# A change to a kernel

A Trainium2 kernel in raw Bass. Each change is traced through the code before it is run; then its result is given, and at the end why.

## The inputs

From the reference program:

~~~python
kernel_name = 'mk_gnn_ffn_d1_gnn_r8_0ea2b2'
~~~

The reference program's inputs, by name, type and shape:

~~~text
x: float32 [1250, 512]
src: int32 [20000]
dst: int32 [20000]
edge_attr_128: float32 [20000, 128]
L0_gnn_W1: float32 [512, 640]
L0_gnn_b1: float32 [512]
L0_gnn_W2: float32 [512, 512]
L0_gnn_b2: float32 [512]
L0_gnn_W_ih: float32 [1536, 512]
L0_gnn_W_hh: float32 [1536, 512]
L0_gnn_b_ih: float32 [1536]
L0_gnn_b_hh: float32 [1536]
L0_gnn_gamma: float32 [512]
L0_gnn_beta: float32 [512]
L0_gnn_run_mean: float32 [512]
L0_gnn_run_var: float32 [512]
L0_ffn_router_w1: float32 [128, 512]
L0_ffn_router_b1: float32 [128]
L0_ffn_router_w2: float32 [8, 128]
L0_ffn_router_b2: float32 [8]
L0_ffn_norm_s_w: float32 [512]
L0_ffn_norm_s_b: float32 [512]
L0_ffn_norm_t_w: float32 [512]
L0_ffn_norm_t_b: float32 [512]
L0_ffn_sp_in_w: float32 [4, 1536, 512]
L0_ffn_sp_in_b: float32 [4, 1536]
L0_ffn_sp_out_w: float32 [4, 512, 512]
L0_ffn_sp_out_b: float32 [4, 512]
L0_ffn_tq_w: float32 [4, 512, 512]
L0_ffn_tq_b: float32 [4, 512]
L0_ffn_tk_w: float32 [4, 512, 512]
L0_ffn_tk_b: float32 [4, 512]
L0_ffn_tv_w: float32 [4, 512, 512]
L0_ffn_tv_b: float32 [4, 512]
L0_ffn_tp_w: float32 [4, 512, 512]
L0_ffn_tp_b: float32 [4, 512]
L0_ffn_cross_in_w: float32 [1536, 512]
L0_ffn_cross_in_b: float32 [1536]
L0_ffn_cross_out_w: float32 [512, 512]
L0_ffn_cross_out_b: float32 [512]
L0_ffn_norm_mlp_w: float32 [512]
L0_ffn_norm_mlp_b: float32 [512]
L0_ffn_mlp_w1: float32 [2048, 512]
L0_ffn_mlp_b1: float32 [2048]
L0_ffn_mlp_w2: float32 [512, 2048]
L0_ffn_mlp_b2: float32 [512]
~~~

## The kernel

This version passes the check below. Parts that the changes do not touch are left out, as marked.

~~~python
from contextlib import ExitStack
import numpy as np
import concourse.bass as bass
from concourse import mybir
F32 = mybir.dt.float32
F16 = mybir.dt.float16
I32 = mybir.dt.int32
U32 = mybir.dt.uint32
ALU = mybir.AluOpType
ACT = mybir.ActivationFunctionType
AX = mybir.AxisListType
N = 1250
E = 20000
D = 512
ED = 128
P = 125
NT = N // P
ET = E // P
GE = 4
NG = ET // GE
GW = GE * P
KD = D // 128
H = 8
HD = D // H
FF = 4 * D
CH = [(0, 500), (500, 500), (1000, 250)]
PB = 2 * P
NC = len(CH)
SG = 64.0
SF = 16.0
EPS = 1e-5
QK_SCALE = HD ** -0.5
MASKED = -60000.0
MASK_GAIN = 2048.0
R32, R16 = 3, 5
AHEAD = 3
PAGE = 5160
EXPERTS = 4
VEC = {}
# ... lines 40 to 43 left out
NV = sum(n for _, n in VEC.values())
ROW = {"b1": 0, "b2": 1, "cv": 2, "cout": 3, "m2": 4}
def program(nc, a, out):
    ctx = ExitStack()
    with ctx:
        def sb(name, shape, dt):
            return ctx.enter_context(nc.sbuf_tensor(name, shape, dt))
        def sem(name):
            return ctx.enter_context(nc.semaphore(name))
        bank = [ctx.enter_context(nc.psum_tensor(f"bank{i}", [128, 512], F32)) for i in range(8)]
        pages = sb("pages", [128, 7 * PAGE], F32)
        page = [None] + [pages[:, i * PAGE:(i + 1) * PAGE] for i in range(7)]
        wide = [pages[:, 2 * s * PAGE:2 * s * PAGE + 8 * N].bitcast(F16).rearrange("p (k n) -> p k n", k=FF // 128)
                for s in range(2)]
        slots = sb("slots", [128, 4, 2, KD, D], F16)
        stage = sb("stage", [128, 4, D], F32)
        scratch = sb("scratch", [128, 2560], F32)
        t32 = scratch[:, 0:1536].rearrange("p (c n) -> p c n", c=NC)
        rowst = scratch[:, 1536:2560].rearrange("p (c n) -> p c n", c=2)
        eah = scratch[:, 0:500].bitcast(F16).rearrange("p (c n) -> p c n", c=2)
        eal = scratch[:, 500:1000].bitcast(F16).rearrange("p (c n) -> p c n", c=2)
        ident = sb("ident", [128, 128], F32)
        gain16 = sb("gain16", [128, 128], F16)
        ones32 = sb("ones32", [P, 1], F32)
        ones16 = sb("ones16", [P, 1], F16)
        blockdiag = sb("blockdiag", [NT, NT, P], F16)
        turns = sb("turns", [128, 1250], F32)
        srcs = turns[0:P, 512:512 + ET].bitcast(I32)
        dstf = turns[0:P, 672:672 + ET]
        win = turns[0:1, 832:832 + 4 * NG].bitcast(I32)
        rw1 = turns[:, 0:512].rearrange("p (k n) -> p k n", k=KD)
        oraw = turns[0:HD + 1, 0:1000].rearrange("p (c n) -> p c n", c=2)
        node_id = sb("node_id", [P, N], F16)
        idx_ring = sb("idx_ring", [P, 2, GE], I32)
        cnt = sb("cnt", [P, NT], F32)
        vec = sb("vec", [128, NV], F32)
        vsp = sb("vsp", [128, 12], F32)
        vtp = sb("vtp", [128, 12], F32)
        rowb = sb("rowb", [P, D], F32)
        stats = sb("stats", [P, NT, 6], F32)
        mv = sb("mv", [P, NT, 2], F32)
        rstd = sb("rstd", [P, NT], F32)
        bsum = sb("bsum", [128, 12], F32)
        bns = sb("bns", [128, 2, KD], F32)
        mxs = sb("mxs", [P, 2, NT, NC], F32)
        mx = sb("mx", [P, 2, NT], F32)
        rinv = sb("rinv", [P, 4], F32)
        onorm = sb("onorm", [128, 500], F32)
# ... lines 92 to 96 left out
        def vcol(name, i=0, n=1):
            at = VEC[name][0] + i
            return vec[:, bass.ds(at, n)]
        def rows(p):
            return page[p][0:P, 0:NT * D].rearrange("p (t d) -> p t d", t=NT)
        def cols(p):
            return page[p][:, 0:KD * N].rearrange("p (k n) -> p k n", k=KD)
        def split(p):
            return page[p][:, 0:KD * N].bitcast(F16).rearrange("p (s k n) -> p s k n", s=2, k=KD)
        def exps32(x, v, w):
            at = v % R32 * 500
            return page[x["p"]][0:P, at:at + w]
        def exps16(x, v, w, part):
            at = R32 * 500 + (2 * (v % R16) + part) * 250
            return page[x["p"]][0:P, at:at + 250].bitcast(F16)[:, 0:w]
        def values(x):
            return page[x["v"]][0:P, 0:NT * H * 129 // 2].bitcast(F16)
        def hidden(s, m, i, n0, w):
            return pages[:, 2 * s * PAGE:2 * s * PAGE + 8 * N].bitcast(F16)[:, bass.ds((4 * m + i) * N + n0, w)]
# ... lines 116 to 132 left out
        proj_d = nc.dram_tensor("proj_d", (N, D), F32, kind="Internal").ap()
        x1_d = nc.dram_tensor("x1_d", (P, NT * D), F32, kind="Internal").ap()
        xl_d = nc.dram_tensor("xl_d", (P, NT * D), F32, kind="Internal").ap()
        xt_d = nc.dram_tensor("xt_d", (128, KD * N), F32, kind="Internal").ap()
        win_d = nc.dram_tensor("win_d", (NG, 4), I32, kind="Internal").ap()
# ... lines 138 to 193 left out
        m_all = sem("m_all")
        m_t = sem("m_t")
        m_sh = sem("m_sh")
# ... lines 197 to 201 left out
        o_den = sem("o_den")
        o_rec = sem("o_rec")
# ... lines 204 to 210 left out
        F_TILES, T_TILES, LOWS = {}, {}, {}
# ... lines 212 to 231 left out
        def since(v, units, ring):
            return ring if v >= ring else v + units - max(w for w in range(units) if w % ring == v)
        def f_read(name):
            return F_TILES[name][1] + NC
        def f_split(name):
            return LOWS[name][1] + NC
        def t_read(name):
            return T_TILES[name][1] + 2
        UNITS = [("w1a", "w1T", None, 0, 0, KD, SG, "P"), ("w1b", "w1T", None, D, 0, 1, SG, "aggT"),
# ... lines 241 to 253 left out
        UNIT = {u[0]: i for i, u in enumerate(UNITS)}
        SLOT = {u[0]: i % 4 for i, u in enumerate(UNITS)}
        BEFORE = {u[0]: UNITS[i - 4][7] if i >= 4 else None for i, u in enumerate(UNITS)}
        SLOT.update(down0=4, down1=5, down2=SLOT["up0"], down3=SLOT["up1"])
        BEFORE.update(down0="co", down1="co", down2="up0", down3="up1")
        extra = page[7][:, 0:2 * KD * D].bitcast(F16).rearrange("p (u s k n) -> p u s k n", u=2, s=2, k=KD)
        def slot(name):
            i = SLOT[name]
            return slots[:, i] if i < 4 else extra[:, i - 4]
        CHUNKS = [(i, k) for i, u in enumerate(UNITS) for k in range(u[5])]
        SPLIT_AT = {}
        for n, (i, k) in enumerate(CHUNKS):
            SPLIT_AT[UNITS[i][0]] = n + 1
        FIRST_AFTER_EDGES = CHUNKS.index((UNIT["hhr"], 0))
        ATT = [dict(n="s", q=7, k=3, ring=2, v=6, o=4, p=1, causal=False),
# ... lines 269 to 285 left out
        def maximum_units(causal):
            if causal:
                return [[(t, k0, min(w, (t + 1) * P - k0), 0, (t + 1) * P - k0 <= w)]
                        for t in range(NT) for k0, w in CH if k0 < (t + 1) * P]
            return ([[(t, k0, w, 0, False)] for t in range(NT) for k0, w in CH[0:2]]
                    + [[(t + r, CH[2][0], PB, r * PB, False) for r in range(2)] for t in range(0, NT, 2)])
# ... lines 292 to 303 left out
        ATT_END = [dict(u=x["u0"] + len(x["units"]) * H, a=x["a0"] + len(x["maxima"]) * H, b=x["b0"] + NC * H)
                   for x in ATT]
        E_BANKS = (0, 1, 6, 7)
        S_BANKS, M_BANKS, O_BANKS = (0, 1, 7), (2, 5), (3, 4)
        def due(x, u, after, head, before):
            nu = len(x["units"])
            for e, c in sorted(x["ends"].items()):
                if e + after == u:
                    yield head, c
                elif e + after - nu == u and before:
                    yield before, c
        def head_loop(engine, body):
            body((0, 0, 0), None, (1, 0, 1))
            with engine.Fori(0, H // 2 - 1) as i:
                body((2 * i + 1, i, 1), (2 * i, i, 0), (2 * i + 2, i + 1, 0))
                body((2 * i + 2, i + 1, 0), (2 * i + 1, i, 1), (2 * i + 3, i + 1, 1))
            body((H - 1, H // 2 - 1, 1), (H - 2, H // 2 - 1, 0), None)
        def tail(x, steps):
            nu = len(x["units"])
            for u in range(nu, nu + 6):
                for after, step in steps:
                    for hd, c in due(x, u, after, (H - 1, H // 2 - 1, 1), None):
                        step(hd, c)
        def operands(x, par):
            return [page[x["ring"]][:, 0:KD * N].bitcast(F16)[:, (4 * par + j) * N:(4 * par + j + 1) * N]
                    for j in range(4)]
        block = ctx.enter_context(nc.Block())
        @block.sync
        def _(sp):
# ... lines 333 to 338 left out
            sp.dma_start(grp_i, a["dst_g"]).then_inc(in_ld, 16)
            sp.dma_start(rowb[:], a["rowv"][0:1, :].to_broadcast([P, D])).then_inc(row_ld, 16)
            def load_weights(first, last, pick):
                for n in range(first, last):
                    i, k = CHUNKS[n]
# ... lines 344 to 353 left out
            def load_operands(x, i, par):
                k_both, k_high, q_high, q_low = operands(x, par)
                def part(src, hi_lo):
                    return page[src][64 * par:64 * par + 64, 0:KD * N].bitcast(F16)[:, bass.ds(i * N + hi_lo * KD * N, N)]
                for dst, src in ((k_both[0:64, :], part(x["k"], 0)), (k_both[64:128, :], part(x["k"], 1)),
                                 (q_high[0:64, :], part(x["q"], 0)), (q_high[64:128, :], part(x["q"], 0))):
                    sp.dma_start(dst, src).then_inc(big_ld[par], 16)
                for dst, src in ((k_high[0:64, :], part(x["k"], 0)), (q_low[0:64, :], part(x["q"], 1))):
                    sp.dma_start(dst, src).then_inc(small_ld[par], 16)
            def attention_operands(a):
                x, nu = ATT[a], len(ATT[a]["units"])
                sp.wait_ge(f_lo, f_split(x["n"] + "k"))
                sp.wait_ge(f_act, f_read(x["n"] + "k"))
                if a == 0:
                    sp.wait_ge(sp_io, 48)
                load_operands(x, 0, 0)
                def head(hd, before, after):
                    if after:
                        sp.wait_ge(s_sc, x["u0"] + hd[0] * nu + 1)
                        load_operands(x, *after[1:])
                head_loop(sp, head)
# ... lines 375 to 391 left out
            sp.wait_ge(f_mm, F_TILES["aggT"][1])
            sp.dma_start(b2f, a["rowv"][ROW["b2"]:ROW["b2"] + 1, :].to_broadcast([NT, D])).then_inc(b2_ld, 16)
            sp.dma_start(rw1, a["rw1T"].rearrange("(k p) n -> p k n", p=128)).then_inc(rw_ld, 16)
            sp.dma_start(rw2[:], a["rw2T"]).then_inc(rw_ld, 16)
# ... lines 396 to 403 left out
            sp.wait_ge(t_ev, t_read("P"))
            sp.dma_start(rowb[:], a["svrow"][bass.ds(ps, 1), :].to_broadcast([P, D])).then_inc(row_ld, 16)
            at = {name: CHUNKS.index((UNIT[name], 0)) for name in ("so", "tv", "to", "cv", "co", "up0", "up1")}
            load_weights(split_s, at["so"], pick)
            attention_operands(0)
            load_weights(at["so"], at["tv"], pick)
            sp.wait_ge(t_ev, t_read("sv"))
            sp.dma_start(rowb[:], a["tvrow"][bass.ds(pt, 1), :].to_broadcast([P, D])).then_inc(row_ld, 16)
            load_weights(at["tv"], at["to"], pick)
            attention_operands(1)
            load_weights(at["to"], at["cv"], pick)
            sp.wait_ge(t_ev, t_read("tv"))
            sp.dma_start(rowb[:], a["rowv"][ROW["cv"]:ROW["cv"] + 1, :].to_broadcast([P, D])).then_inc(row_ld, 16)
            load_weights(at["cv"], at["co"], pick)
            attention_operands(2)
            load_weights(at["co"], at["up0"], pick)
            sp.wait_ge(t_ev, t_read("cv"))
            sp.dma_start(rowb[:], a["rowv"][ROW["cout"]:ROW["cout"] + 1, :].to_broadcast([P, D])).then_inc(row_ld, 16)
            load_weights(at["up0"], at["up1"], pick)
            sp.wait_ge(y_st, 1)
            sp.dma_start(rowb[:], a["rowv"][ROW["m2"]:ROW["m2"] + 1, :].to_broadcast([P, D])).then_inc(row_ld, 16)
            load_weights(at["up1"], len(CHUNKS), pick)
            for j in range(NT):
# ... lines 427 to 430 left out
        def _(pool):
            pool.memset(ident[:], 0.0).then_inc(pool_c, 1)
            pool.memset(blockdiag[:], 0.0).then_inc(pool_c, 1)
            pool.memset(tri, 1.0).then_inc(pool_c, 1)
            pool.iota(node_id[:], pattern=[[1, N]], base=0, channel_multiplier=0,
# ... lines 436 to 441 left out
            for o in range(2):
                pool.affine_select(out=tri[:, o, :], in_=tri[:, o, :], compare_op=ALU.is_ge, fill=0.0,
                                   base=-1 - o, pattern=[[1, NG]], channel_multiplier=-1).then_inc(pool_c, 1)
            def split_weights(first, last):
                for n in range(first, last):
                    i, k = CHUNKS[n]
# ... lines 448 to 456 left out
                    pool.tensor_scalar(stage[:, n % 4, :], stage[:, n % 4, :], scale, 1.0,
                                       ALU.mult, ALU.mult).then_inc(w_sc, 1)
                    pool.wait_ge(w_sc, n + 1)
                    pool.tensor_copy(slot(name)[:, 0, k, :], stage[:, n % 4, :]).then_inc(w_hi, 1)
# ... lines 461 to 488 left out
        def _(pe):
# ... lines 490 to 504 left out
            def f_transpose(name, src, start_waits):
                for s, v in start_waits:
                    pe.wait_ge(s, v)
                g0 = F_TILES[name][0]
                for k in range(KD):
                    for c, (n0, w) in enumerate(CH):
                        pe.wait_ge(f_act, g0 + k * NC + c + 1)
                        for q in range(w // P):
                            mm = pe.transpose(bank[c][:, q * P:(q + 1) * P],
                                              rows(src)[:, n0 // P + q, k * 128:(k + 1) * 128], ident[0:P, 0:P])
                        mm.then_inc(f_mm, 1)
# ... lines 516 to 528 left out
            def of(p):
                return lambda s, k, n: split(p)[:, s, k, n]
# ... lines 531 to 541 left out
            def group(n0, s):
                pe.wait_ge(ea_lo, n0 + 1 + 2)
                for q in range(GE):
                    pe.wait_ge(e_sum, n0 * GE + q - GE + 1 + 2 * GE)
                    for m, (x, wt) in enumerate(((eah, 0), (eah, 1), (eal, 0))):
                        mm = pe.matmul(bank[E_BANKS[q]][0:P, :], x[:, s, q * P:(q + 1) * P],
                                       slot("w1b")[:, wt, 0, :], start=(m == 0), stop=(m == 2))
                    mm.then_inc(e_mm, 1)
# ... lines 550 to 572 left out
            pe.wait_ge(agg_done, 1)
            pe.transpose(bank[7][0:NT, 0:P], cnt[:], ident[0:P, 0:P]).then_inc(c_mt, 1)
            f_transpose("aggT", 5, [])
            pe.wait_ge(f_lo, f_split("aggT"))
# ... lines 577 to 607 left out
            for j in range(NT):
                pe.wait_ge(t_ev, t0 + j + 1)
                for k in range(KD):
                    mm = pe.transpose(bank[3 + j % 2][0:P, k * 128:(k + 1) * 128], cols(2)[:, k, j * P:(j + 1) * P], ident[:])
                mm.then_inc(t_mm, 1)
            for j in range(NT):
                pe.wait_ge(ln_tile, j + 1)
                for k in range(KD):
                    mm = pe.matmul(bank[7][:, k:k + 1], rows(2)[:, j, k * 128:(k + 1) * 128], ones32[:],
                                   start=(j == 0 and k == 0), stop=(j == NT - 1), skip_group_check=True)
            mm.then_inc(r_mm, 1)
            pe.wait_ge(r_act, 1)
# ... lines 620 to 627 left out
            def queries_keys(at, x):
                n = at["n"]
                pe.wait_ge(w_split, SPLIT_AT[n + "k" if n == "c" else n + "q"])
                pe.wait_ge(f_lo, f_split({"s": "xn", "t": "cq", "c": "to"}[n]))
                if n != "c":
                    f_gemm(n + "q", [(n + "q", x)], [])
                f_gemm(n + "k", [(n + "k", x)], [])
            def attention(a, x, source):
# ... lines 636 to 638 left out
                def maxima(h, par, e):
                    k_both, _, q_high, _ = operands(x, par)
                    n = x["a0"] + h * nm + e
                    b = bank[M_BANKS[(par * nm + e) % 2]]
                    pe.wait_ge(a_mx, n - 2 + 1 + 2)
                    todo = []
                    for t, k0, w, at, diagonal in x["maxima"][e]:
                        todo.append((b[0:P, at:at + w], q_high[0:HD, t * P:(t + 1) * P], k_both[0:HD, k0:k0 + w]))
                        if diagonal:
                            todo.append((b[0:P, at + w - P:at + w], gain16[0:P, 0:P], mask_t))
# ... lines 649 to 651 left out
                def scores(h, par, u):
                    k_both, k_high, q_high, q_low = operands(x, par)
                    (c, pieces), v = units[u], par * nu + u
                    n = x["u0"] + h * nu + u
# ... lines 656 to 658 left out
                    for s, n0, w, at, diagonal in pieces:
                        t0 = CH[c][0] + n0
                        todo.append((b[0:P, at:at + w], k_both[:, s * P:(s + 1) * P], q_high[:, t0:t0 + w]))
                        todo.append((b[0:P, at:at + w], k_high[0:HD + NT, s * P:(s + 1) * P], q_low[0:HD + NT, t0:t0 + w]))
                        if diagonal:
                            todo.append((b[0:P, at:at + P], gain16[0:P, 0:P], mask_s))
# ... lines 665 to 667 left out
                def weigh(h, par, u):
                    (c, pieces), v = units[u], par * nu + u
                    n = x["u0"] + h * nu + u
                    o = bank[O_BANKS[(par * NC + c) % 2]]
                    if u in firsts:
                        pe.wait_ge(o_raw, x["b0"] + NC * h + c - 2 + 1 + 2)
                    pe.wait_ge(s_plo, n + 1 + R32)
                    todo = []
                    for s, n0, w, at, _ in pieces:
                        highs = vals[:, bass.ds(s * H * 129 + h * 129, HD + 1)]
                        lows = vals[:, bass.ds(s * H * 129 + h * 129 + HD + 1, HD)]
                        todo.append((o[0:HD + 1, n0:n0 + w], highs, exps16(x, v, 500, 0)[:, at:at + w]))
                        todo.append((o[0:HD + 1, n0:n0 + w], highs, exps16(x, v, 500, 1)[:, at:at + w]))
                        todo.append((o[0:HD, n0:n0 + w], lows, exps16(x, v, 500, 0)[:, at:at + w]))
                    for m, (o_, l, r) in enumerate(todo):
                        mm = pe.matmul(o_, l, r, start=(u in firsts and m == 0),
                                       stop=(u in x["ends"] and m == len(todo) - 1), skip_group_check=True)
                    mm.then_inc(s_pv, 1)
                def big_loaded(i, par):
                    pe.wait_ge(big_ld[par], 64 * (4 * a + 1) + 64 * i)
                def small_loaded(i, par):
                    pe.wait_ge(small_ld[par], 32 * (4 * a + 1) + 32 * i)
                    pe.wait_ge(m_sh, 2 * (x["h0"] + 2 * i + par) + 2)
                def turn(h, par):
                    pe.wait_ge(m_all, x["h0"] + h + 1)
                    pe.transpose(bank[6][0:NT, 0:P], mx[:, par, :], ident[0:P, 0:P]).then_inc(m_t, 1)
                def turn_sums(hd, c):
                    n = x["b0"] + NC * hd[0] + c
                    pe.wait_ge(o_raw, n + 1 + 2)
                    pe.wait_ge(o_norm, n - 1 + 1 + 1)
                    for j in range(CH[c][1] // P):
                        mm = pe.matmul(bank[6][0:P, 504 + j:505 + j],
                                       oraw[HD:HD + 1, (hd[2] * NC + c) % 2, j * P:(j + 1) * P],
                                       ident[HD:HD + 1, HD:HD + 1], start=(j == 0), stop=(j == CH[c][1] // P - 1),
                                       skip_group_check=True)
                    mm.then_inc(o_den, 1)
                def spread(hd, c):
                    pe.wait_ge(o_rec, x["b0"] + NC * hd[0] + c + 1)
                    for j in range(CH[c][1] // P):
                        mm = pe.matmul(bank[6][HD:128, j * P:(j + 1) * P], rinv[:, j:j + 1].to_broadcast([P, HD]),
                                       ident[0:P, 0:P], start=(j == 0), stop=(j == CH[c][1] // P - 1),
                                       skip_group_check=True)
                    mm.then_inc(o_bc, 1)
                def head(hd, before, after):
                    h, _, par = hd
                    for u in range(nu):
                        if u + AHEAD < nu:
                            scores(h, par, u + AHEAD)
                        elif after:
                            if u + AHEAD == nu:
                                small_loaded(*after[1:])
                            scores(after[0], after[2], u + AHEAD - nu)
                        if after:
                            for e in x["early"][u]:
                                if e == 0:
                                    big_loaded(*after[1:])
                                maxima(after[0], after[2], e)
                        weigh(h, par, u)
                        for one in due(x, u, 2, hd, before):
                            spread(*one)
                        for one in due(x, u, 1, hd, before):
                            turn_sums(*one)
                        if after and u == nu - 5:
                            turn(after[0], after[2])
                t0 = T_TILES[x["n"] + "v"][0]
                pe.wait_ge(w_split, SPLIT_AT[x["n"] + "v"])
                for j in range(NT):
                    pe.wait_ge(t_ev, t0 + j + 1)
                    for k in range(KD):
                        for m, (p, r) in enumerate(((0, 0), (0, 1), (1, 0))):
                            mm = pe.matmul(bank[3 + j % 2][0:P, :], split(source)[:, p, k, j * P:(j + 1) * P],
                                           slot(x["n"] + "v")[:, r, k, :], start=(k == 0 and m == 0),
                                           stop=(k == KD - 1 and m == 2))
                    mm.then_inc(t_mm, 1)
                    for e in x["first"][j]:
# ... lines 743 to 755 left out
            def attention_over(k):
                return [(o_ev, ATT_END[k]["b"] + 2), (s_exp, ATT_END[k]["u"] + 3), (a_mx, ATT_END[k]["a"] + 2)]
# ... lines 758 to 774 left out
        def _(act):
            def f_tile(name, i, c, w, t_dst, hi_dst, func, scale, bias):
                g, lw = F_TILES[name][0] + i * NC + c, LOWS[name][0] + i * NC + c
                act.wait_ge(f_mm, g + 1)
                act.wait_ge(f_lo, lw + 1)
                act.activation(t_dst, bank[c][:, 0:w], func, bias=bias, scale=scale)
                act.activation(hi_dst, bank[c][:, 0:w], func, bias=bias, scale=scale).then_inc(f_act, 1)
            def f_evac(name, dst, scale, bias, func=ACT.Identity):
                with act.Fori(0, KD) as i:
                    for c, (n0, w) in enumerate(CH):
                        f_tile(name, i, c, w, t32[:, c, 0:w], dst(0, i, n0, w), func, scale, bias(i))
            def page_of(p):
                return lambda s, i, n0, w: page[p][:, 0:KD * N].bitcast(F16)[:, bass.ds(i * N + s * KD * N + n0, w)]
            def layer_norm_sd(k):
                act.wait_ge(ln_var, k)
                act.activation(rstd[:], rstd[:], ACT.Sqrt).then_inc(ln_sd, 1)
            def vecs(name):
                return lambda i: vcol(name, i)
# ... lines 793 to 800 left out
            def attributes(n0, s):
                act.wait_ge(ea_ld[s], 16 * ((n0 - s) // 2 + 1) if isinstance(n0, int) else n0[1])
                n0 = n0 if isinstance(n0, int) else n0[0]
                if not isinstance(n0, int) or n0:
                    act.wait_ge(e_mm, n0 * GE)
                act.activation(eah[:, s, :], eas[:, s, :], ACT.Copy).then_inc(ea_hi, 1)
            def relus(n0, s):
                behind = act.value_load(win[:, bass.ds(n0 * 4 + 3, 1)], min_val=NT, max_val=NG * NT + NT)
                act.wait_ge(s_mm, behind)
                for q in range(GE):
                    n = n0 * GE + q
                    act.wait_ge(e_sum, n + 1 + 2 * GE)
                    act.activation(relu[:, s * GE + q, 0, :], esum[:, q % 2, :], ACT.Relu).then_inc(e_hi, 1)
# ... lines 814 to 825 left out
            for gate, p, b in (("r", 6, 0), ("z", 7, KD)):
                with act.Fori(0, KD) as i:
                    for c, (n0, w) in enumerate(CH):
                        act.wait_ge(f_mm, F_TILES[gate][0] + i * NC + c + 1)
                        act.activation(page[p][:, bass.ds(i * N + n0, w)], bank[c][:, 0:w], ACT.Sigmoid,
                                       bias=bsum[:, bass.ds(i + b, 1)], scale=1.0 / SG).then_inc(f_act, 1)
            with act.Fori(0, KD) as i:
                for c, (n0, w) in enumerate(CH):
                    act.wait_ge(n_hr, i * NC + c + 1)
                    act.activation(page[4][:, bass.ds(i * N + n0, w)], t32[:, c, 0:w], ACT.Tanh,
                                   bias=vcol("b_ih", i + 2 * KD), scale=1.0 / SG).then_inc(f_act, 1)
            act.wait_ge(t_ev, t_read("x1"))
            act.dma_start(x1_d, page[1][0:P, 0:NT * D]).then_inc(sp_io, 16)
# ... lines 839 to 842 left out
            act.wait_ge(r_mm, 1)
            act.activation(rs[:, 0:KD], bank[7][:, 0:KD], ACT.Copy, scale=1.0 / N).then_inc(r_act, 1)
            act.wait_ge(r_mm, 2)
            act.activation(rs[:, 4:5], bank[7][:, 8:9], ACT.Gelu, bias=vcol("rb1")).then_inc(r_act, 1)
# ... lines 847 to 852 left out
            act.dma_start(xt_d, page[6][:, 0:KD * N]).then_inc(sp_io, 16)
            def value_highs(x, a):
                t0 = T_TILES[x["n"] + "v"][0]
                with act.Fori(0, NT // 2) as i:
                    for b in range(2):
                        act.wait_ge(t_ev, t0 + 2 * i + b + 1 + 2)
                        act.activation(
                            values(x)[:, bass.ds((2 * i + b) * H * 129, H * 129)].rearrange(
                                "p (h c) -> p h c", h=H)[:, :, 0:HD],
                            rowst[0:P, b, :].rearrange("p (h c) -> p h c", h=H), ACT.Copy).then_inc(v_hi, 1)
            def exponentials(x):
                nu = len(x["units"])
                def exps(h, par, u):
                    n, v = x["u0"] + h * nu + u, par * nu + u
                    w = sum(piece[2] for piece in x["units"][u][1])
                    b = bank[S_BANKS[v % 3]]
                    act.wait_ge(s_sc, n + 1)
                    act.wait_ge(s_plo, n - since(v, 2 * nu, R32) + 1 + R32)
                    act.activation(exps32(x, v, w), b[0:P, 0:w], ACT.Exp, scale=QK_SCALE)
                    act.wait_ge(s_pv, n - since(v, 2 * nu, R16) + 1 + R16)
                    act.activation(exps16(x, v, w, 0), b[0:P, 0:w], ACT.Exp, scale=QK_SCALE).then_inc(s_exp, 1)
                def outputs(hd, c):
                    n, at = x["b0"] + NC * hd[0] + c, (hd[2] * NC + c) % 2
                    u = [e for e in x["ends"] if x["ends"][e] == c][0]
                    act.wait_ge(s_pv, x["u0"] + hd[0] * nu + u + 1 + R16)
                    act.wait_ge(o_norm, n - 2 + 1 + 1)
                    act.activation(oraw[:, at, 0:CH[c][1]], bank[O_BANKS[at]][0:HD + 1, 0:CH[c][1]],
                                   ACT.Copy).then_inc(o_raw, 1)
                def output_high(hd, c):
                    n, (n0, w) = x["b0"] + NC * hd[0] + c, CH[c]
                    at = slice(64 * hd[2], 64 * hd[2] + 64)
                    act.wait_ge(o_norm, n + 1 + 1)
                    act.activation(page[x["o"]][at, 0:KD * N].bitcast(F16)[:, bass.ds(hd[1] * N + n0, w)],
                                   onorm[at, 0:w], ACT.Copy).then_inc(o_hi, 1)
                def head(hd, before, after):
                    for u in range(nu):
                        if u + 2 < nu:
                            exps(hd[0], hd[2], u + 2)
                        elif after:
                            exps(after[0], after[2], u + 2 - nu)
                        for one in due(x, u, 0, hd, before):
                            outputs(*one)
                        for one in due(x, u, 4, hd, before):
                            output_high(*one)
                for u in range(2):
                    exps(0, 0, u)
                head_loop(act, head)
                tail(x, [(4, output_high)])
            x = ATT[0]
            act.wait_ge(eb_ld, 32)
            f_evac("sq", page_of(7), 1.0 / SF, lambda i: vsp[:, bass.ds(i, 1)])
            f_evac("sk", page_of(3), 1.0 / SF, lambda i: vsp[:, bass.ds(i + KD, 1)])
            act.wait_ge(sp_io, 48)
            value_highs(x, 0)
            exponentials(x)
            f_evac("so", page_of(1), 1.0 / SF, lambda i: vsp[:, bass.ds(i + 2 * KD, 1)])
            f_evac("cq", page_of(2), 1.0 / SF, vecs("cq_b"))
            x = ATT[1]
            f_evac("tq", page_of(1), 1.0 / SF, lambda i: vtp[:, bass.ds(i, 1)])
            f_evac("tk", page_of(6), 1.0 / SF, lambda i: vtp[:, bass.ds(i + KD, 1)])
            value_highs(x, 1)
            exponentials(x)
            act.wait_ge(small_ld[1], 32 * 8)
            act.dma_start(page[1][:, 0:KD * N], xt_d).then_inc(back, 16)
            with act.Fori(0, KD) as i:
                for c, (n0, w) in enumerate(CH):
# ... lines 919 to 939 left out
        def _(dve):
# ... lines 941 to 943 left out
            def link(ins):
                chain.k += 1
                ins.then_inc(link_s, 1)
                dve.wait_ge(link_s, chain.start + chain.k)
            def row_stats(j, src):
                return dve.bn_stats(stats[:, j, :], rows(src)[:, j, :])
            def layer_norm(k, src, dst, have_stats=False, tile_out=None):
                if not have_stats:
                    for j in range(NT):
                        last = row_stats(j, src)
                    link(last)
                for j in range(NT):
                    last = dve.bn_aggr(mv[:, j, :], stats[:, j, :])
                link(last)
                dve.tensor_scalar(rstd[:], mv[:, :, 1], EPS, None, ALU.add).then_inc(ln_var, 1)
                dve.wait_ge(ln_sd, k)
                link(dve.reciprocal(rstd[:], rstd[:]))
                for j in range(NT):
                    last = dve.tensor_scalar(rows(dst)[:, j, :], rows(src)[:, j, :], mv[:, j, 0:1], rstd[:, j:j + 1],
                                             ALU.subtract, ALU.mult)
                    if tile_out:
                        last.then_inc(ln_tile, 1)
                        tile_out(j)
                if tile_out:
                    dve.wait_ge(ln_tile, NT)
                else:
                    last.then_inc(ln_out, 1)
                    dve.wait_ge(ln_out, k - 1 if k > 1 else k)
            def low(name, i, c, w, t_src, hi_src, lo_dst):
                dve.wait_ge(f_act, F_TILES[name][0] + i * NC + c + 1 + NC)
                dve.tensor_tensor(lo_dst, t_src, hi_src, ALU.subtract).then_inc(f_lo, 1)
            def page_of(p):
                return lambda s, i, n0, w: page[p][:, 0:KD * N].bitcast(F16)[:, bass.ds(i * N + s * KD * N + n0, w)]
            def f_lows(name, dst):
                with dve.Fori(0, KD) as i:
                    for c, (n0, w) in enumerate(CH):
                        low(name, i, c, w, t32[:, c, 0:w], dst(0, i, n0, w), dst(1, i, n0, w))
            dve.memset(ones16[:], 1.0)
            dve.memset(ones32[:], 1.0)
            dve.memset(rows(5), 0.0)
            dve.memset(lg[:], -3e38)
            link(dve.memset(cnt[:], 0.0))
            dve.wait_ge(pool_c, 8)
            dve.tensor_scalar(gain16[:], ident[:], MASK_GAIN, None, ALU.mult).then_inc(dve_c, 1)
            dve.wait_ge(in_ld, 64)
            dve.tensor_tensor(bsum[:, 0:8], vec[:, VEC["b_ih"][0]:VEC["b_ih"][0] + 8],
                              vec[:, VEC["b_hh"][0]:VEC["b_hh"][0] + 8], ALU.add)
            dve.tensor_scalar(bsum[:, 8:12], vec[:, VEC["b_hh"][0] + 8:VEC["b_hh"][0] + 12], SG, None, ALU.mult)
            v0 = VEC["gamma"][0]
            dve.tensor_scalar(bns[:, 0, :], vec[:, v0 + 12:v0 + 16], EPS, None, ALU.add)
            dve.wait_ge(x_ld, 16 * NT)
            layer_norm(1, 1, 6)
            for k in range(KD):
                for c, (n0, w) in enumerate(CH):
                    low("hT", k, c, w, cols(2)[:, k, n0:n0 + w], split(3)[:, 0, k, n0:n0 + w],
                        split(3)[:, 1, k, n0:n0 + w])
            dve.tensor_copy(dstf, dsts)
            link(dve.tensor_copy(grp_f, grp_i))
            dve.tensor_reduce(gw[:, 0:1], grp_f, AX.X, ALU.min)
            link(dve.tensor_reduce(gw[:, 1:2], grp_f, AX.X, ALU.max))
            edges_of_tiles = node_id[0:NG, P:N:P]
            for q in range(2):
                last = dve.tensor_scalar(gw[:, 2 + 9 * q:11 + 9 * q], edges_of_tiles, gw[:, q:q + 1], None, ALU.is_le)
            link(last)
            for q in range(2):
                last = dve.tensor_reduce(gw[:, 21 + q:22 + q], gw[:, 2 + 9 * q:11 + 9 * q], AX.X, ALU.add)
            link(last)
            link(dve.tensor_scalar(gw[:, 23:24], gw[:, 22:23], 1.0, None, ALU.add))
            dve.tensor_tensor(gw[:, 20:21], gw[:, 23:24], gw[:, 21:22], ALU.subtract).then_inc(win_s, 1)
            dve.wait_ge(win_s, 2)
            dve.tensor_copy(gwi[:, 0:1], gw[:, 21:22])
            dve.tensor_copy(gwi[:, 1:2], gw[:, 23:24])
            link(dve.tensor_scalar(gw[:, 24:26], bank[7][0:NG, 0:2], float(NT), None, ALU.add))
            link(dve.tensor_tensor(gw[:, 24:25], gw[:, 24:25], gw[:, 21:22], ALU.subtract))
            dve.tensor_copy(gwi[:, 2:4], gw[:, 24:26]).then_inc(win_s, 1)
            dve.wait_ge(row_ld, 16)
            t0 = T_TILES["P"][0]
            with dve.Fori(0, NT // 2) as i:
                for b in range(2):
                    dve.wait_ge(t_mm, t0 + 2 * i + b + 1)
                    dve.wait_ge(p_st[b], 16 * i + 16)
                    dve.scalar_tensor_tensor(out=rowst[0:P, b, :], in0=bank[3 + b][0:P, :], scalar=1.0 / SG,
                                             in1=rowb[:], op0=ALU.mult, op1=ALU.add).then_inc(t_ev, 1)
            def tiles(n0, s, gath_done):
                def relu_low(q):
                    dve.wait_ge(e_hi, n0 * GE + q + 1 + 2)
                    dve.scalar_tensor_tensor(out=relu[:, s * GE + q, 1, :], in0=esum[:, q % 2, :], scalar=0.0,
                                             in1=relu[:, s * GE + q, 0, :], op0=ALU.max,
                                             op1=ALU.subtract).then_inc(e_lo, 1)
                for q in range(GE):
# ... lines 1034 to 1037 left out
                    dve.scalar_tensor_tensor(out=esum[:, q % 2, :], in0=bank[E_BANKS[q]][0:P, :], scalar=1.0 / SG,
                                             in1=gath[:, s * GE + q, :], op0=ALU.mult, op1=ALU.add).then_inc(e_sum, 1)
                    dve.tensor_scalar(onehot[:, s * GE + q, :], node_id[:], dstf[:, bass.ds(n, 1)], None, ALU.is_equal)
                    if q >= 1:
                        relu_low(q - 1)
                relu_low(GE - 1)
            def windows(n0):
                first, end, number = (dve.value_load(win[:, bass.ds(n0 * 4 + c, 1)], min_val=lo, max_val=hi)
                                      for c, lo, hi in ((0, 0, NT - 1), (1, 1, NT), (2, 1, NG * NT + NT)))
                with dve.Fori(first, end) as j:
                    dve.wait_ge(s_mm, number + j + 1)
                    dve.wait_ge(s_add, number + j)
                    dve.tensor_tensor(page[5][0:P, bass.ds(j * D, D)], page[5][0:P, bass.ds(j * D, D)],
                                      bank[2][0:P, :], ALU.add)
                    dve.tensor_tensor(cnt[:, bass.ds(j, 1)], cnt[:, bass.ds(j, 1)], bank[5][0:P, 0:1],
                                      ALU.add).then_inc(s_add, 1)
# ... lines 1054 to 1067 left out
            link(dve.tensor_tensor(cntb.rearrange("p (a b) -> p a b", a=NT),
                                   bank[7][0:NT, 0:P].unsqueeze(1).to_broadcast([NT, NT, P]), blockdiag[:], ALU.mult))
            link(dve.tensor_scalar(b2f, b2f, SG, None, ALU.mult))
            dve.tensor_copy(cnth[:, 0, :], cntb)
            link(dve.tensor_copy(b2h[:, 0, :], b2f))
# ... lines 1073 to 1079 left out
            def new_front(i, c, n0, w):
                dve.wait_ge(f_mm, F_TILES["n"][0] + i * NC + c + 1)
                r = page[6][:, bass.ds(i * N + n0, w)]
                link(dve.scalar_tensor_tensor(out=t32[:, c, 0:w], in0=bank[5 + c][:, 0:w],
                                              scalar=bsum[:, bass.ds(i + 8, 1)], in1=r, op0=ALU.add, op1=ALU.mult))
                dve.tensor_tensor(t32[:, c, 0:w], t32[:, c, 0:w], bank[c][:, 0:w], ALU.add).then_inc(n_hr, 1)
            def new_back(i):
                n, h, d, z = (page[p][:, bass.ds(i * N, N)] for p in (4, 2, 6, 7))
                dve.wait_ge(f_act, F_TILES["n"][0] + (i + 1) * NC + NC)
                link(dve.tensor_tensor(d, h, n, ALU.subtract))
                link(dve.tensor_tensor(d, d, z, ALU.mult))
                link(dve.tensor_tensor(d, d, n, ALU.add))
                link(dve.tensor_scalar(d, d, bns[:, 0, bass.ds(i, 1)], bns[:, 1, bass.ds(i, 1)], ALU.mult, ALU.add))
                dve.tensor_tensor(h, h, d, ALU.add).then_inc(n_new, 1)
            base = chain.start + chain.k
# ... lines 1095 to 1108 left out
            for j in range(NT + 1):
# ... lines 1110 to 1112 left out
                if j:
                    dve.wait_ge(t_ev, t0 + j + 2)
                    last = row_stats(j - 1, 1)
            link(last)
            def next_stats(j):
                if j:
                    dve.wait_ge(ln_tile, j)
                    row_stats(j - 1, 2)
# ... lines 1121 to 1136 left out
            def values_out(x, a, maxima):
                t0 = T_TILES[x["n"] + "v"][0]
                dve.wait_ge(row_ld, 16 * (a + 2))
                dve.memset(values(x).rearrange("p (s c) -> p s c", c=129)[:, :, HD:HD + 1], 1.0)
                for par in range(2):
                    last = dve.memset(operands(x, par)[1][HD:HD + NT, :], 1.0 / QK_SCALE)
                last.then_inc(eight, 1)
                for j in range(NT):
                    dve.wait_ge(t_mm, t0 + j + 1)
                    dve.wait_ge(v_lo, a * NT + j - 2 + 1 + 1 if j >= 2 else a * NT + 1)
                    dve.scalar_tensor_tensor(out=rowst[0:P, j % 2, :], in0=bank[3 + j % 2][0:P, :], scalar=1.0 / SF,
                                             in1=rowb[:], op0=ALU.mult, op1=ALU.add).then_inc(t_ev, 1)
                    for e in x["first"][j]:
                        maxima(0, 0, e)
                    v = values(x)[:, j * H * 129:(j + 1) * H * 129].rearrange("p (h c) -> p h c", h=H)
                    dve.wait_ge(v_hi, a * NT + j + 1)
                    dve.wait_ge(t_ev, t0 + j + 1 + 2)
                    dve.tensor_tensor(v[:, :, HD + 1:2 * HD + 1], rowst[0:P, j % 2, :].rearrange("p (h c) -> p h c", h=H),
                                      v[:, :, 0:HD], ALU.subtract).then_inc(v_lo, 1)
            def attention(x, a):
                units, nu, nm = x["units"], len(x["units"]), len(x["maxima"])
                def prob_low(h, par, u):
                    n, v = x["u0"] + h * nu + u, par * nu + u
                    w = sum(piece[2] for piece in units[u][1])
                    dve.wait_ge(s_exp, n + 1 + 3)
                    dve.tensor_tensor(exps16(x, v, w, 1), exps32(x, v, w), exps16(x, v, w, 0),
                                      ALU.subtract).then_inc(s_plo, 1)
                def maxima(h, par, e):
                    pieces = x["maxima"][e]
                    t, k0, w, _, _ = pieces[0]
                    b = bank[M_BANKS[(par * nm + e) % 2]]
                    dve.wait_ge(a_mm, x["a0"] + h * nm + e + 1)
                    dve.tensor_reduce(mxs[:, par, t:t + len(pieces), k0 // 500],
                                      b[0:P, 0:len(pieces) * w].rearrange("p (a n) -> p a n", a=len(pieces)), AX.X,
                                      ALU.max).then_inc(a_mx, 1)
                def all_maxima(h, par):
                    dve.wait_ge(a_mx, x["a0"] + h * nm + nm + 2)
                    dve.tensor_reduce(mx[:, par, :], mxs[:, par, :, :], AX.X, ALU.max).then_inc(m_all, 1)
                def shifts(h, par, half):
                    t = slice(half * NT // 2, (half + 1) * NT // 2)
                    dve.wait_ge(m_t, x["h0"] + h + 1)
                    dve.scalar_tensor_tensor(
                        out=operands(x, par)[3][HD:HD + NT, :].rearrange("p (a b) -> p a b", a=NT)[:, t, :],
                        in0=bank[6][0:NT, 0:P].unsqueeze(1).to_broadcast([NT, NT // 2, P]), scalar=-QK_SCALE,
                        in1=blockdiag[:, t, :], op0=ALU.mult, op1=ALU.mult).then_inc(m_sh, 1)
                def invert(hd, c):
                    n = x["b0"] + NC * hd[0] + c
                    dve.wait_ge(o_den, n + 1)
                    dve.reciprocal(rinv[:, 0:CH[c][1] // P], bank[6][0:P, 504:504 + CH[c][1] // P]).then_inc(o_rec, 1)
                def normalise(hd, c):
                    n, w = x["b0"] + NC * hd[0] + c, CH[c][1]
                    at = slice(64 * hd[2], 64 * hd[2] + 64)
                    dve.wait_ge(o_bc, n + 1)
                    dve.wait_ge(o_ev, n - 1 + 1 + 2)
                    dve.tensor_tensor(onorm[at, 0:w], bank[6][HD:128, 0:w], oraw[0:HD, (hd[2] * NC + c) % 2, 0:w],
                                      ALU.mult).then_inc(o_norm, 1)
                def output_low(hd, c):
                    n, (n0, w) = x["b0"] + NC * hd[0] + c, CH[c]
                    at = slice(64 * hd[2], 64 * hd[2] + 64)
                    hi, lo = (page[x["o"]][at, 0:KD * N].bitcast(F16)[:, bass.ds(hd[1] * N + (p * KD * N + n0), w)]
                              for p in range(2))
                    dve.wait_ge(o_hi, n + 1)
                    dve.tensor_tensor(lo, onorm[at, 0:w], hi, ALU.subtract).then_inc(o_ev, 1)
                def head(hd, before, after):
                    h, _, par = hd
                    for u in range(nu):
                        for one in due(x, u, 2, hd, before):
                            invert(*one)
                        if u + 1 < nu:
                            prob_low(h, par, u + 1)
                        elif after:
                            prob_low(after[0], after[2], 0)
                        if after:
                            for e in x["early"][u]:
                                maxima(after[0], after[2], e)
                            if u == nu - 6:
                                all_maxima(after[0], after[2])
                        for one in due(x, u, 5, hd, before):
                            output_low(*one)
                        for one in due(x, u, 3, hd, before):
                            normalise(*one)
                        if after and u in (nu - 5, nu - 4):
                            shifts(after[0], after[2], u - (nu - 5))
                link(dve.memset(mxs[:], -3e38))
                values_out(x, a, maxima)
                all_maxima(0, 0)
                for half in range(2):
                    shifts(0, 0, half)
                prob_low(0, 0, 0)
                head_loop(dve, head)
                tail(x, [(2, invert), (3, normalise), (5, output_low)])
            f_lows("sq", page_of(7))
            f_lows("sk", page_of(3))
            dve.wait_ge(sp_io, 48)
            attention(ATT[0], 0)
            f_lows("so", page_of(1))
            f_lows("cq", page_of(2))
            f_lows("tq", page_of(1))
            f_lows("tk", page_of(6))
            attention(ATT[1], 1)
            dve.wait_ge(back, 16)
            g0, l0 = F_TILES["to"][0], LOWS["to"][0]
            with dve.Fori(0, KD) as i:
                for c, (n0, w) in enumerate(CH):
                    dve.wait_ge(f_mm, g0 + i * NC + c + 1)
                    dve.wait_ge(f_lo, l0 + i * NC + c + 1)
                    dve.scalar_tensor_tensor(out=t32[:, c, 0:w], in0=bank[c][:, 0:w], scalar=1.0 / SF,
                                             in1=page[1][:, bass.ds(i * N + n0, w)], op0=ALU.mult,
                                             op1=ALU.add).then_inc(to_sum, 1)
                for c, (n0, w) in enumerate(CH):
# ... lines 1247 to 1254 left out
            for j in range(NT):
                last = dve.tensor_tensor(rows(5)[:, j, :], rows(5)[:, j, :], rowb[:], ALU.add)
            last.then_inc(y_st, 1)
            dve.wait_ge(y_st, 1)
            t0 = T_TILES["co"][0]
            with dve.Fori(0, NT // 2) as i:
                for b in range(2):
                    dve.wait_ge(t_mm, t0 + 2 * i + b + 1)
                    y = page[5][0:P, bass.ds((2 * i + b) * D, D)]
                    dve.scalar_tensor_tensor(out=y, in0=bank[3 + b][0:P, :], scalar=1.0 / SF, in1=y, op0=ALU.mult,
                                             op1=ALU.add).then_inc(t_ev, 1)
                for b in range(2):
                    dve.wait_ge(t_ev, t0 + 2 * i + b + 1 + 2)
                    last = dve.bn_stats(stats[:].rearrange("p t s -> p (t s)")[:, bass.ds((2 * i + b) * 6, 6)],
                                        page[5][0:P, bass.ds((2 * i + b) * D, D)])
                last.then_inc(co_stats, 1)
            dve.wait_ge(co_stats, NT // 2)
            layer_norm(4, 5, 3, True)
# ... lines 1273 to 1278 left out
            for j in range(NT):
                last = dve.tensor_tensor(rows(5)[:, j, :], rows(5)[:, j, :], rowb[:], ALU.add)
            last.then_inc(xs_done, 1)
            dve.wait_ge(xs_done, 1)
            for m in range(4):
                f_lows(f"up{m}", lambda s, i, n0, w: hidden(s, m, i, n0, w))
            t0 = T_TILES["down"][0]
            with dve.Fori(0, NT // 2) as i:
                for b in range(2):
                    dve.wait_ge(t_mm, t0 + 2 * i + b + 1)
                    y = page[5][0:P, bass.ds((2 * i + b) * D, D)]
                    dve.scalar_tensor_tensor(out=y, in0=bank[3 + b][0:P, :], scalar=1.0 / SF, in1=y, op0=ALU.mult,
                                             op1=ALU.add).then_inc(t_ev, 1)
def kernel(**inputs):
# ... lines 1293 to 1297 left out
    def fm(x):
        return x.reshape(-1, 128).T
    def fm4(x):
        return x.reshape(x.shape[0], -1, 128).transpose(0, 2, 1)
# ... lines 1302 to 1326 left out
    a = {k: nc.dram_tensor("in_" + k, x.shape, mybir.dt.from_np(x.dtype), kind="ExternalInput").ap()
         for k, x in arrays.items()}
    out = nc.dram_tensor("out", (N, D), F32, kind="ExternalOutput").ap()
# ... lines 1330 to 1334 left out
~~~

## The check

Each version is built for the chip and then run in the instruction-level simulator with its race detector on. The run must end, and the outputs must be finite and agree with the reference within bounds. A version can fail by a data race, a semaphore race, a deadlock, NaN or inf, wrong values, a read of memory that it has not written, or a refusal by the build. The simulator fills memory that was never written with NaN and refuses most reads of bytes that still belong to an earlier tile. The race detector takes semaphore waits and drains, with what follows from them, as order. Queue order serves between TensorE's matmuls and transposes, except in the row-tile case below; on another engine it does not order a compute instruction's write after an earlier compute instruction's read, whatever the distance. It also counts as data races, when nothing orders them, two engines on one PSUM bank and 32-partition quadrant, reads included; two matmuls from different row tiles of one tiling mode into one bank and quadrant; and two Pool instructions in which different Q7 cores both read or both write the same 16 partitions, the cores being counted from each operand's start partition. A wait on an engine's compute instruction covers its earlier compute instructions. Most reads of SBUF or PSUM bytes last written under another tensor's name are refused, padding included.

## Change 1, to the kernel above

~~~diff
--- before.py
+++ after.py
@@ -64,6 +64,7 @@
         eal = scratch[:, 500:1000].bitcast(F16).rearrange("p (c n) -> p c n", c=2)
         ident = sb("ident", [128, 128], F32)
         gain16 = sb("gain16", [128, 128], F16)
+        negdiag = sb("negdiag", [NT, NT], F32)
         ones32 = sb("ones32", [P, 1], F32)
         ones16 = sb("ones16", [P, 1], F16)
         blockdiag = sb("blockdiag", [NT, NT, P], F16)
@@ -687,10 +688,10 @@
                     pe.wait_ge(big_ld[par], 64 * (4 * a + 1) + 64 * i)
                 def small_loaded(i, par):
                     pe.wait_ge(small_ld[par], 32 * (4 * a + 1) + 32 * i)
-                    pe.wait_ge(m_sh, 2 * (x["h0"] + 2 * i + par) + 2)
+                    pe.wait_ge(m_sh, x["h0"] + 2 * i + par + 1)
                 def turn(h, par):
                     pe.wait_ge(m_all, x["h0"] + h + 1)
-                    pe.transpose(bank[6][0:NT, 0:P], mx[:, par, :], ident[0:P, 0:P]).then_inc(m_t, 1)
+                    pe.transpose(bank[M_BANKS[0]][0:NT, 0:P], mx[:, par, :], ident[0:P, 0:P]).then_inc(m_t, 1)
                 def turn_sums(hd, c):
                     n = x["b0"] + NC * hd[0] + c
                     pe.wait_ge(o_raw, n + 1 + 2)
@@ -871,6 +872,12 @@
                     act.activation(exps32(x, v, w), b[0:P, 0:w], ACT.Exp, scale=QK_SCALE)
                     act.wait_ge(s_pv, n - since(v, 2 * nu, R16) + 1 + R16)
                     act.activation(exps16(x, v, w, 0), b[0:P, 0:w], ACT.Exp, scale=QK_SCALE).then_inc(s_exp, 1)
+                def shifts(h, par):
+                    act.wait_ge(m_t, x["h0"] + h + 1)
+                    for t in range(NT):
+                        last = act.activation(operands(x, par)[3][HD:HD + NT, t * P:(t + 1) * P], bank[M_BANKS[0]][0:NT, 0:P],
+                                              ACT.Copy, scale=negdiag[:, t:t + 1])
+                    last.then_inc(m_sh, 1)
                 def outputs(hd, c):
                     n, at = x["b0"] + NC * hd[0] + c, (hd[2] * NC + c) % 2
                     u = [e for e in x["ends"] if x["ends"][e] == c][0]
@@ -894,6 +901,9 @@
                             outputs(*one)
                         for one in due(x, u, 4, hd, before):
                             output_high(*one)
+                        if after and u == nu - 5:
+                            shifts(after[0], after[2])
+                shifts(0, 0)
                 for u in range(2):
                     exps(0, 0, u)
                 head_loop(act, head)
@@ -984,6 +994,7 @@
             dve.memset(lg[:], -3e38)
             link(dve.memset(cnt[:], 0.0))
             dve.wait_ge(pool_c, 8)
+            dve.tensor_scalar(negdiag[:], ident[0:NT, 0:NT], -QK_SCALE, None, ALU.mult)
             dve.tensor_scalar(gain16[:], ident[:], MASK_GAIN, None, ALU.mult).then_inc(dve_c, 1)
             dve.wait_ge(in_ld, 64)
             dve.tensor_tensor(bsum[:, 0:8], vec[:, VEC["b_ih"][0]:VEC["b_ih"][0] + 8],
@@ -1172,13 +1183,6 @@
                 def all_maxima(h, par):
                     dve.wait_ge(a_mx, x["a0"] + h * nm + nm + 2)
                     dve.tensor_reduce(mx[:, par, :], mxs[:, par, :, :], AX.X, ALU.max).then_inc(m_all, 1)
-                def shifts(h, par, half):
-                    t = slice(half * NT // 2, (half + 1) * NT // 2)
-                    dve.wait_ge(m_t, x["h0"] + h + 1)
-                    dve.scalar_tensor_tensor(
-                        out=operands(x, par)[3][HD:HD + NT, :].rearrange("p (a b) -> p a b", a=NT)[:, t, :],
-                        in0=bank[6][0:NT, 0:P].unsqueeze(1).to_broadcast([NT, NT // 2, P]), scalar=-QK_SCALE,
-                        in1=blockdiag[:, t, :], op0=ALU.mult, op1=ALU.mult).then_inc(m_sh, 1)
                 def invert(hd, c):
                     n = x["b0"] + NC * hd[0] + c
                     dve.wait_ge(o_den, n + 1)
@@ -1215,13 +1219,9 @@
                             output_low(*one)
                         for one in due(x, u, 3, hd, before):
                             normalise(*one)
-                        if after and u in (nu - 5, nu - 4):
-                            shifts(after[0], after[2], u - (nu - 5))
                 link(dve.memset(mxs[:], -3e38))
                 values_out(x, a, maxima)
                 all_maxima(0, 0)
-                for half in range(2):
-                    shifts(0, 0, half)
                 prob_low(0, 0, 0)
                 head_loop(dve, head)
                 tail(x, [(2, invert), (3, normalise), (5, output_low)])
~~~

### Trace

1. The diff, hunk by hunk.
- New SBUF tensor `negdiag`, [10, 10] fp32, on partitions 0..9.
- PE `small_loaded`: the `m_sh` threshold goes from `2*(h0+2i+par)+2` to `h0+2i+par+1`.
- PE `turn`: the transpose of `mx[:, par, :]` moves from `bank[6][0:10, 0:125]` to `bank[M_BANKS[0]]`, which is bank 2.
- ACT gains `shifts(h, par)`: a wait on `m_t`, ten Copy activations from `bank[2][0:10, 0:125]` into `q_low[64:74, t*125:(t+1)*125]` with `scale=negdiag[:, t:t+1]`, and one `m_sh` increment.
- ACT calls `shifts` at `u == nu - 5` for the next head and once before the first `exps`.
- DVE writes `negdiag` from `ident[0:10, 0:10]` times `-QK_SCALE`.
- DVE `shifts` and its three call sites are removed.

2. The `m_sh` count. ACT increments once per head, on the last of ten activations. With h0 = 0: head 0 gives 1; head 1 (i=0, par=1) waits for 0+0+1+1 = 2; head 4 (i=2, par=0) waits for 5; head 7 (i=3, par=1) waits for 8. The counts match one increment per head, and a wait on the last activation covers the nine before it. The PE prologue for head 0 is left out; if it uses `small_loaded(0, 0)` it waits for 1, which the prologue `shifts(0, 0)` supplies.

3. Values. Row p of block t receives `bank[2][p, :] * negdiag[p, t]`, which is `-0.125 * max` for p = t and zero elsewhere. The removed line computed `in0 * -QK_SCALE * blockdiag[:, t, :]`, the same pattern. Ten blocks of 125 columns cover all 1250 columns of `q_low`. The arithmetic is unchanged.

4. Who writes `negdiag` before its first read? DVE writes it after `dve.wait_ge(pool_c, 8)`, the wait that also guards the read of `ident` for `gain16`. ACT first reads it after `act.wait_ge(m_t, h0+1)`; `m_t` follows `pe.wait_ge(m_all, ...)`, and `m_all` is incremented by a later DVE `tensor_reduce`. That wait covers earlier DVE instructions, so the write is ordered before the read.

5. Operand legality. ScalarE may read PSUM, and the Trainium skill, "ScalarE: Activation LUTs", allows scale as a per-partition pointer operand. Input and scale start at partition 0, the output at partition 64. The printed `output_high` keeps input and output on the same partitions, so no printed ACT line tests this shift. The existing Copy lines use an immediate scale only. Whether the builder accepts a pointer scale with Copy, or this partition offset, the Trainium skill does not say; this stays open as a possible refusal.

6. Who else uses bank 2 during attention? PE `maxima` writes `bank[M_BANKS[(par * nm + e) % 2]]` on partitions 0..124 after `pe.wait_ge(a_mx, n - 2 + 1 + 2)`, and DVE `maxima` reduces it after `a_mm`. For the non-causal attention `maximum_units` gives 10×2 + 5 = 25 units, so nm = 25. For par = 0, even e use bank 2, including e = 24; for par = 1, (25+e) % 2 = 0 at odd e. The transpose region [0:10, 0:125] overlaps these bytes.

7. Can `turn` overwrite maxima that DVE still reads? `turn` waits for `m_all >= h0+h+1`. `all_maxima` first waits `a_mx >= a0 + h*nm + nm + 2`, which, with the offset of 2 seen in `attention_over`, means that all nm reductions of head h have finished. The transpose therefore follows every DVE read of that head's maxima, and this direction is closed.

8. The other direction, inside the head loop: do ACT's reads of bank 2 precede the next PE maxima write? While head h runs, `turn(h+1)` comes at u = nu-5, and `small_loaded(h+1)` at u = nu-3, since `u + AHEAD == nu` with AHEAD = 3. Maxima of head h+1 all fall at or before u = nu-6, because DVE places `all_maxima` there and waits on its own reductions. Maxima of head h+2 start in the body of head h+1, after the `m_sh` wait at u = nu-3 of body h. For h = 0: `turn(1)`, ACT `shifts(1)` raises `m_sh` to 2, PE waits for 2, then maxima of head 2. For h = 6: `m_sh` reaches 8, and no maxima follow in body 7. DVE reads of those later maxima follow `a_mm`, hence the same wait. The loop is ordered.

9. The prologue. The lines after `for e in x["first"][j]:` on PE are left out. The printed `head` starts at u = 0 with `scores(h, par, 3)`, so scores 0..2 of head 0 are issued before it, and they read `q_low[0:74]`, which needs the `m_sh` wait. Maxima of head 1 in body 0 come later on the PE queue than that wait. On the printed lines bank 2 has no unordered writer here. After attention, `f_gemm` writes banks 0..2 long after the last `m_sh` wait.

10. ACT's writes into `q_low[64:74]` against earlier PE reads. The slot of parity par was last read by the scores of head h-2. Those matmuls precede `turn(h)` on the PE queue, and ACT waits on `m_t`, whose transpose covers them. The DMA in `load_operands` writes `q_low[0:64]` only. For head 0 the ring page's earlier users precede the same `m_t` chain that guarded the removed DVE write.

11. Deadlock? ACT at u = nu-5 has issued `exps(nu-3)`, needing `scores(nu-3)` from PE u = nu-6. It then waits for `m_t`. PE at u = nu-5 needs, before `turn`: `scores(nu-2)`, whose bank was freed by `exps(nu-5)`; `weigh(nu-5)`, needing `prob_low(nu-5)` from DVE u = nu-6 and, as the first unit of chunk 2, `o_raw` from ACT `outputs` of chunk 0; `turn_sums` of chunk 1, needing ACT `outputs` and DVE `normalise` at earlier u; and `m_all` from DVE u = nu-6. None needs ACT beyond u = nu-5. In the prologue, `shifts(0, 0)` follows `value_highs`, which DVE needs before `all_maxima(0, 0)`, so that order holds.

12. The waits that leave with the DVE block. `dve.wait_ge(m_t, h0+h+1)` ordered DVE's bank 6 accesses against the transpose, which no longer touches bank 6. Bank 6 keeps `turn_sums`, `invert`, `spread` and `normalise`. Did the removed waits order these? `turn_sums(n)` waits on `o_norm` for `normalise(n-1)`, which follows `invert(n-1)` on DVE; `invert` waits `o_den`; `spread` waits `o_rec`; `normalise` waits `o_bc`. `invert(n)` rewrites `rinv` after `o_den(n)`, which covers `spread(n-1)` on PE. The chain stands without `m_t`. The `mx` write of head h+2 against `turn(h)`'s read: `all_maxima` follows DVE's `a_mm` waits on later PE matmuls, which cover that transpose.

13. Written-bits. The transpose in bank 2 may clear bits, but it falls between complete maxima groups, and no accumulation is open there at that point.

14. Weighing. No fault follows from the printed lines. The riskiest new access is ACT's read of bank 2 beside the maxima traffic; it is closed by `pe.wait_ge(m_all, ...)` before the transpose and by `pe.wait_ge(m_sh, x["h0"] + 2 * i + par + 1)` after it. The open items are a refusal of the pointer-scaled Copy and the unseen PE prologue. The version is expected to pass.

Verdict before the run: it passes the check (chance of passing: 62 in 100).

### Result

The version passed the check.

## Why change 1 passed

A near version failed with a data race:

~~~text
PsumBankConflict: PSUM bank conflict (core 0): DVE READ(bank6) and the earlier PE WRITE(bank6) both use PSUM bank 6, partitions 0-31, and nothing orders them: the earlier instruction is PE instruction #3084 and engine DVE is only synchronized with PE instructions through #3083.
Prior Instruction I-6953 :  PE Matmult wait:S[m_all]>=2 out=[dt.float32@bank6_set:[[512, 10], [1, 125]]] in=[dt.float32@ident_set:[[128, 125], [1, 125]], dt.float32@mx_set+10:[[20, 125], [1, 10]]] start_tensor_calc=True stop_tensor_calc=True is_transpose=True tile_size=(128, 32) tile_position=(0, 0)  update:S[m_t]++1
[cut]
~~~

From that version to this one:

~~~diff
--- before.py
+++ after.py
@@ -692,5 +692,5 @@
                 def turn(h, par):
                     pe.wait_ge(m_all, x["h0"] + h + 1)
-                    pe.transpose(bank[6][0:NT, 0:P], mx[:, par, :], ident[0:P, 0:P]).then_inc(m_t, 1)
+                    pe.transpose(bank[M_BANKS[0]][0:NT, 0:P], mx[:, par, :], ident[0:P, 0:P]).then_inc(m_t, 1)
                 def turn_sums(hd, c):
                     n = x["b0"] + NC * hd[0] + c
@@ -876,5 +876,5 @@
                     act.wait_ge(m_t, x["h0"] + h + 1)
                     for t in range(NT):
-                        last = act.activation(operands(x, par)[3][HD:HD + NT, t * P:(t + 1) * P], bank[6][0:NT, 0:P],
+                        last = act.activation(operands(x, par)[3][HD:HD + NT, t * P:(t + 1) * P], bank[M_BANKS[0]][0:NT, 0:P],
                                               ACT.Copy, scale=negdiag[:, t:t + 1])
                     last.then_inc(m_sh, 1)
~~~

The fragile place is the PSUM bank of the `turn` transpose. The change deletes the DVE `shifts`, and with it `dve.wait_ge(m_t, x["h0"] + h + 1)`, the only printed wait of DVE on that transpose. DVE still reads bank 6 in `invert` and `normalise` with `o_den` and `o_bc` as the only waits there on PE.

The near version kept the transpose in `bank[6]`. The message names it: the PE write with `wait:S[m_all]>=2` and `update:S[m_t]++1`, which is `turn` for head 1. DVE was synchronized only through #3083, one short of #3084. The reader is likely `invert`, whose `turn_sums` stands just before `turn` in `head`. Its columns from 504 do not overlap 0..124, but the rule is bank and quadrant. The Trainium skill, "PSUM — Partial Sum Buffer", states that disjoint columns of one bank and quadrant still collide, and the message agrees. In the original kernel the `m_t` wait, at the end of DVE's `u == nu - 5`, protected those later reads.

With `bank[M_BANKS[0]]`, bank 2, the other users during attention are the maxima matmuls and DVE's reductions. `pe.wait_ge(m_all, ...)` puts the transpose after every reduction of that head. `pe.wait_ge(m_sh, x["h0"] + 2 * i + par + 1)` at `u + AHEAD == nu` puts the next head's maxima, and so their reductions, after ACT's ten reads.

The trace in hindsight. Step 1 miscounts: the diff removes two call sites of the DVE `shifts`, one in `head` and one in the prologue loop, not three; nothing later rests on that count. Steps 7, 8 and 12 decided it: bank 2 is bracketed by `m_all` and `m_sh`, and the removed `m_t` wait guarded a transpose that has left bank 6. The run settles step 5's doubt: the builder accepts Copy with a pointer scale and an output at partition 64; on the chip, not run. Step 9 rested on the left-out PE prologue, step 8 on the left-out `x["early"]`, step 11 on the left-out bank wait in `scores`, and step 3 on the left-out fill of `blockdiag`. The pass shows that none of these produced a race, a hang or a wrong value in the simulator.

To carry over. When work moves to another engine and takes a wait on a PE write to PSUM with it, list the accesses that the old engine still makes to that bank and quadrant, disjoint columns included. If the write moves to another bank, find the wait before it and the wait after its last read against that bank's other users.
